# A change to a kernel

A Trainium2 kernel in raw Bass for eight cores. Each change is traced through the code before it is run; then its result is given, and at the end why.

## The inputs

From the reference program:

~~~python
kernel_name = 'mk_seq_preln_d1_jaxref_1024_330d30'
def setup_inputs(seed: int = 0):
    np.random.seed(seed)
    _w = jnp.asarray
    def _L0_attn_setup():
        import jax, jax.numpy as jnp
        import numpy as np
        KEY_DIM = 64
        key = jax.random.key(seed)
        ks = jax.random.split(key, 5)
        B, N, D, H, K, V = (2, 2048, 1024, 16, 64, 64)
        scale = 0.02
        return {'x': jax.random.normal(ks[0], (B, N, D), dtype=jnp.float32), 'query_proj': jax.random.normal(ks[1], (H, K, D), dtype=jnp.float32) * scale, 'key_proj': jax.random.normal(ks[2], (D, K), dtype=jnp.float32) * scale, 'value_proj': jax.random.normal(ks[3], (D, V), dtype=jnp.float32) * scale, 'output_proj': jax.random.normal(ks[4], (D, H, V), dtype=jnp.float32) * scale}
    _L0_attn_in = _L0_attn_setup()
    def _L0_ffn_setup():
        import jax, jax.numpy as jnp
        import numpy as np
        D_MODEL = 1024
        M = 64
        INNER = 16
        key = jax.random.key(seed)
        ks = jax.random.split(key, 9)
        def init(k, shape, fan_in):
            bound = 1.0 / np.sqrt(fan_in)
            return jax.random.uniform(k, shape, jnp.float32, -bound, bound)
        x = jax.random.normal(ks[0], (16, 4096, D_MODEL), dtype=jnp.float32)
        Win = init(ks[1], (D_MODEL, M), D_MODEL)
        bin_ = init(ks[2], (M,), D_MODEL)
        W1 = init(ks[3], (M, INNER), 1)
        b1 = init(ks[4], (M, INNER), 1)
        W2 = init(ks[5], (M, INNER), INNER)
        b2 = init(ks[6], (M,), INNER)
        Wout = init(ks[7], (M, D_MODEL), M)
        bout = init(ks[8], (D_MODEL,), M)
        return {'x': x, 'Win': Win, 'bin_': bin_, 'W1': W1, 'b1': b1, 'W2': W2, 'b2': b2, 'Wout': Wout, 'bout': bout}
    _L0_ffn_in = _L0_ffn_setup()
    _d = {
        "L0_attn_x": _L0_attn_in["x"],
        "L0_attn_query_proj": _L0_attn_in["query_proj"],
        "L0_attn_key_proj": _L0_attn_in["key_proj"],
        "L0_attn_value_proj": _L0_attn_in["value_proj"],
        "L0_attn_output_proj": _L0_attn_in["output_proj"],
        "L0_ffn_Win": _L0_ffn_in["Win"],
        "L0_ffn_bin_": _L0_ffn_in["bin_"],
        "L0_ffn_W1": _L0_ffn_in["W1"],
        "L0_ffn_b1": _L0_ffn_in["b1"],
        "L0_ffn_W2": _L0_ffn_in["W2"],
        "L0_ffn_b2": _L0_ffn_in["b2"],
        "L0_ffn_Wout": _L0_ffn_in["Wout"],
        "L0_ffn_bout": _L0_ffn_in["bout"],
    }
    _x0 = _d["L0_attn_x"]
    _d["L0_attn_x"] = jax.random.normal(jax.random.fold_in(jax.random.key(seed), 1), (4, 4096, 1024), dtype=_x0.dtype)
    del _x0
    return _d
~~~

## The kernel

This version passes the check below. Parts that the changes do not touch are left out, as marked.

~~~python
import contextlib
import math
import numpy as np
import ml_dtypes
import concourse.bass as bass
import concourse.mybir as mybir
from concourse.bass_utils import run_bass_kernel_spmd
from concourse.alu_op_type import AluOpType as ALU
F32 = mybir.dt.float32
BF16 = mybir.dt.bfloat16
AF = mybir.ActivationFunctionType
D = 1024
DCH = 8
NOWN = 2048
NFULL = 4096
NHP = 8
NK = 4
NTW = 512
NTILES = 32
# ... lines 20 to 23 left out
SEGS = [(0, hp, 4 * sl, 4 * sl + 4) for sl in range(2) for hp in range(4)]
# ... lines 25 to 28 left out
OFFS = [[] if k == 0 else [(2 * o + 1) * 16 // OFF[k][i] for o in range(OFF[k][i])] for k, i, _, _ in SEGS]
CHUNKS = [[c for c in range(a, b) if c not in OFFS[s]] for s, (_, _, a, b) in enumerate(SEGS)]
OFF_TILES = [(s, o) for s in range(len(SEGS)) for o in range(len(OFFS[s]))]
OFF_NO = {t: j for j, t in enumerate(OFF_TILES)}
SEG_AT = [0]
for _c in CHUNKS:
    SEG_AT.append(SEG_AT[-1] + len(_c))
NG = SEG_AT[-1]
SEG_OF = [s for s in range(len(SEGS)) for _ in CHUNKS[s]]
NE = 6
# ... lines 39 to 44 left out
def last_part(s):
    return SEGS[s][3] == 32
def queries_of(s):
    k, i, a, b = SEGS[s]
    return [("Q", k, c) for c in ([i] if k < LAST else [2 * (i % 4), 2 * (i % 4) + 1])]
def pv_at(s, r):
    d = 1 if SEGS[s][0] == 0 else 2
    if r < d:
        return []
    if r < 3 * d:
        return list(range(3 * (r - d), 3 * (r - d) + 3))
    return [2 * r, 2 * r + 1]
def phase_a_order():
    def slab(s):
        return [("tr", i, 0) for i in range(4 * s, 4 * s + 4)] + [("K", s, 0)]
# ... lines 60 to 67 stand in the diff
QUERIES_IN = [[], [], [], [], [0, 1, 2], [3], [4, 5], [6, 7]]
def output_parts(b):
    op = [[("op", 4 * b + t, h) for h in range(2)] for t in range(4)]
    fo = [("fo", 4 * b + t, h) for t in range(4) for h in range(2)]
    return op + [[], [("s2", b, 0)], fo[0:4], fo[4:8]]
def later_order():
    o = []
    for p in range(24):
# ... lines 76 to 87 left out
        at = SEG_AT[len(SEGS) - 24 + p]
        o += [(at + 26 * n // len(uses), u) for n, u in enumerate(uses)]
    return o + [(NG, ("ot", LAST, NHP - 1))]
USES = phase_a_order()
USE_NO = {u: n for n, u in enumerate(USES)}
def needs(u):
    kind, a, b = u
    if kind == "Q":
        return [("onr", 8 * (a - 2) + b + 1 if a >= 2 else 0)]
    if kind == "E":
        return [("sev", max(USE_NO.get(q, 1 << 20) for q in queries_of(OFF_TILES[a][0])) + 1)]
    if kind == "ot":
        return [("onr", 8 * a + b + 1)]
    if kind in ("op", "oq"):
        return [("otd", heads_of(a) + 1)]
    if kind == "s2":
        return [("trd", NTILES + GROUPS[a][-1] + 1)]
    if kind == "fo":
        return [("g2c", GROUP_OF[a] + 1)]
    return []
# ... lines 108 to 111 left out
def heads_moved(n):
    k = 8 * LAST
    return 16 * (n // 2 + 1) if n < k else 16 * (k // 2) + 32 * ((n - k) // 2 + 1)
class Dry:
# ... lines 116 to 157 stand in the diff
            else:
                return None
# ... lines 160 to 248 stand in the diff
    x_oth = nc.dram_tensor("x_oth", [NOWN, D], F32, kind="ExternalInput").ap()
    wq_d = nc.dram_tensor("wq", [NHP, 128, DCH * 128], F32, kind="ExternalInput").ap()
    wk_d = nc.dram_tensor("wk", [128, DCH * 64], F32, kind="ExternalInput").ap()
# ... lines 252 to 255 left out
    w1p_d = nc.dram_tensor("w1p", [128, 8], F32, kind="ExternalInput").ap()
    b1p_d = nc.dram_tensor("b1p", [128, 8], F32, kind="ExternalInput").ap()
    w2p_d = nc.dram_tensor("w2p", [128, 8], F32, kind="ExternalInput").ap()
    bin2_d = nc.dram_tensor("bin2", [128, 1], F32, kind="ExternalInput").ap()
# ... lines 260 to 269 left out
    with st:
# ... lines 271 to 279 left out
        wkb = sbuf("wkb", [128, DCH, 128], BF16)
# ... lines 281 to 286 left out
        w1p = sbuf("w1p_s", [128, 8], F32)
        b1p = sbuf("b1p_s", [128, 8], F32)
        b1adj = sbuf("b1adj", [128, 8], F32)
        w2p = sbuf("w2p_s", [128, 8], F32)
        bin2 = sbuf("bin2_s", [128, 1], F32)
# ... lines 292 to 301 left out
        ot = sbuf("ot", [128, 2, NHP, NTW], BF16)
# ... lines 303 to 305 left out
        oacc = sbuf("oacc", [128, NHP, 2, 260], F32)
        zrec = sbuf("zrec", [128, 2, 2, 4, 1], F32)
        on = sbuf("on", [128, 2, 4, 128], BF16)
# ... lines 309 to 325 left out
        osum = obk[:, :].rearrange("p (h x) -> p h x", h=2)[:, :, 0:260]
        idl = sem("ident_load")
        small = sem("small_loads")
# ... lines 329 to 331 left out
        wkl, wvl, wpl, winl, woutl = (sem(n + "_load") for n in ("wk", "wv", "wp", "win", "wout"))
# ... lines 333 to 340 left out
        b1s = sem("b1adj_set")
        bns = sem("bn_stats")
        agg = sem("ln_aggr")
        nrm = sem("normed")
        sev = sem("side_evac")
        oev = sem("o_evac")
        rcp = sem("z_recip")
        onr = sem("o_normed")
        ffn = sem("ffn_op")
        gac = sem("g_accum")
        g2c = sem("g2_cast")
        pol = sem("poly_step")
        exv = sem("exped_by_dve")
# ... lines 354 to 367 left out
        smd = sem("side_mm")
        wkd = sem("wk_doubled")
# ... lines 370 to 376 left out
        pvd = sem("pv_mm")
        epv = sem("off_pv_mm")
        trl = [sem(f"tile_transposed{q}") for q in range(4)]
        otl = [sem(f"heads_transposed{q}") for q in range(2)]
# ... lines 381 to 389 left out
        def wait_ev(e, n):
            if n >= 0:
                e.wait_ge(sev, n + 1)
# ... lines 393 to 399 left out
        def pe_side(te, note, choose=None):
            for n in range(len(USES) + (2 * len(OFF_TILES) + len(later_order()) if choose else 0)):
                while n == len(USES) and choose() is None:
                    yield "later"
                kind, a, b = USES[n]
# ... lines 405 to 417 stand in the diff
                    parts = [(0, 3), (3, 4)] if a == 1 else [(0, 4)]
                    for t0, t1 in parts:
                        tr = USE_NO["tr", 4 * a + t1 - 1, 0]
# ... lines 421 to 465 stand in the diff
                    for c in range(4):
                        r = te.transpose(view[:, c * 128:(c + 1) * 128], on[:, b % 2, c, :], identb[:])
                elif kind in ("op", "oq"):
# ... lines 469 to 475 stand in the diff
                    te.wait_ge(otl[done % 2], heads_moved(done))
# ... lines 477 to 488 stand in the diff
                    for t in GROUPS[a]:
# ... lines 490 to 502 stand in the diff
                    te.wait_ge(g2c, gi + 1)
                    r = te.matmul(bank[:], g2b[:, t * 128:(t + 1) * 128],
                                  woutb[:, b * 512:(b + 1) * 512], start=True, stop=True)
                r.then_inc(smd, 1)
                note("smd", n + 1)
        def pv_half(te, s, h):
            k, hp, a, b = SEGS[s]
# ... lines 510 to 528 left out
        def ln_stats_a(v, li):
            q = li % 4
            wait_x(v, li)
            v.bn_stats(lnst[:, q, 0:6], xt(li)[:, 0:512])
        def ln_stats_b(v, li):
            q = li % 4
            v.bn_stats(lnst[:, q, 6:12], xt(li)[:, 512:1024]).then_inc(bns, 1)
            v.wait_ge(bns, li + 1)
            v.bn_aggr(lnmv[:, q, :], lnst[:, q, :]).then_inc(agg, 1)
        def ln_stats(v, li):
            ln_stats_a(v, li)
            ln_stats_b(v, li)
        def ln_norm(v, li):
            q = li % 4
            v.wait_ge(rsd, li + 1)
            if 4 <= li < 8:
                v.wait_ge(ptr, li - 3)
            elif li < NTILES + 4:
                if li >= 8:
                    v.wait_ge(smd, USE_NO["tr", li - 4, 0] + 1)
            else:
                v.wait_ge(trl[q], 16 * ((li - NTILES) // 4))
# ... lines 551 to 584 stand in the diff
                        v.wait_ge(onr, 8)
                    elif b == 0 and a >= 2:
                        v.wait_ge(exv, a - 1)
                    v.tensor_scalar(ez_i[a % 2][:, b * 512:(b + 1) * 512], bank[:],
                                    (127 - POLY_SHIFT) * 2.0 ** 23, 0.0, op0=ALU.add,
                                    op1=ALU.max).then_inc(sev, 1)
                elif kind == "tr":
                    v.tensor_copy(r1t[:, slab_buf(a // 4), :, (a % 4) * 128:(a % 4 + 1) * 128],
                                  bank[:, :].bitcast(BF16).rearrange("p (j t) -> p j t", t=128)
                                  ).then_inc(sev, 1)
                elif kind == "K":
                    v.tensor_scalar(k2t[:, a * 512:(a + 1) * 512], bank[:], SCORE_SCALE, None,
                                    op0=ALU.mult).then_inc(sev, 1)
# ... lines 598 to 613 left out
                elif kind == "s2":
                    w = 128 * len(GROUPS[a])
                    v.wait_ge(g2c, a)
                    v.tensor_copy(s2sb[:, 0:w], bank[:, 0:w]).then_inc(sev, 1)
                else:
                    t = a % 4
                    xh = xbuf[:, t, b * 512:(b + 1) * 512]
                    v.tensor_tensor(xh, xh, bank[:], op=ALU.add).then_inc(sev, 1)
                    note("sev", n + 1)
                    yield [], 75
                    v.wait_ge(sev, n + 1)
                    if a == 0 and b == 0:
# ... lines 626 to 656 stand in the diff
                    if p:
                        yield [], 75
                        v.wait_ge(ffn, f + 2 * p + 2)
                    if p == 1:
                        v.scalar_tensor_tensor(ga, hr[0][:, 0:w], b2h[:], hh, op0=ALU.add,
                                               op1=ALU.add).then_inc(gac, 1)
                    elif 1 < p < 7:
                        v.wait_ge(gac, 6 * a + p - 1)
                        v.tensor_tensor(ga, gb, hh, op=ALU.add).then_inc(gac, 1)
                    elif p == 7:
                        v.wait_ge(gac, 6 * a + 6)
                        v.tensor_tensor(g2b[:, 0:w], gb, hh, op=ALU.add).then_inc(g2c, 1)
                note("g2c", a + 1)
# ... lines 670 to 676 stand in the diff
                                op1=ALU.bitwise_or).then_inc(pol, 1)
                yield [], 75
                v.tensor_scalar(z_i, z_i, -0x800000, None, op0=ALU.bitwise_and).then_inc(pol, 1)
                yield [], 117
                v.wait_ge(pol, 5 * j + 1)
                v.scalar_tensor_tensor(eu, em, POLY[0], em, op0=ALU.add, op1=ALU.mult).then_inc(pol, 1)
                yield [], 117
                v.scalar_tensor_tensor(ew, em, POLY[2], em, op0=ALU.add, op1=ALU.mult).then_inc(pol, 1)
                yield [], 130
                v.wait_ge(pol, 5 * j + 4)
                v.scalar_tensor_tensor(ew, ew, POLY[3], z, op0=ALU.add, op1=ALU.mult).then_inc(pol, 1)
                yield [("epv", j - NE + 1)], 132
                v.wait_ge(pol, 5 * j + 5)
                if j >= NE:
                    v.wait_ge(epv, j - NE + 1)
# ... lines 692 to 699 stand in the diff
        block = st.enter_context(nc.Block())
        @block.tensor
        def _(te):
            gen = pe_side(te, lambda *a: None)
            next(gen)
            te.wait_ge(idl, 16)
            for step in range(5):
                if step < 4:
                    te.wait_ge(nrm, step + 1)
                    if step >= 2:
                        te.wait_ge(pta, step - 1)
# ... lines 711 to 729 left out
                if i == 0:
                    te.wait_ge(wkd, 1)
                if i >= 2:
                    te.wait_ge(kev, i - 1)
                for j in range(DCH):
                    r = te.matmul(kbank[i % 2], wkb[:, j, :], r1t[:, 0, j, i * 128:(i + 1) * 128],
# ... lines 736 to 742 stand in the diff
                if g + 2 < NG:
                    s = SEG_OF[g + 2]
                    k, hp, a, b = SEGS[s]
                    r = g + 2 - SEG_AT[s]
                    if r == 0 and s > 0:
                        wait_ev(te, max(USE_NO.get(q, -1) for q in queries_of(s)))
                    if s == 0:
                        te.wait_ge(kev, min(r + 2, 4))
                    elif k == 0 and hp == 0 and (a + r) % 4 == 0:
                        wait_ev(te, USE_NO["K", (a + r) // 4, 0])
                    if g >= 0:
                        te.wait_ge(ex, g + 1)
                    mc = CHUNKS[s][r]
                    for hh in range(2):
                        mm = te.matmul(sps[g % 2][:, hh * 512:(hh + 1) * 512],
                                       k2t[64 * hh:64 * hh + 64, mc * 128:(mc + 1) * 128],
                                       queries(k, hp, hh), start=True, stop=True)
# ... lines 760 to 766 stand in the diff
                    for h in pv_at(s, g - SEG_AT[s]):
                        if h == 0 and s > 0:
                            before = SEGS[s - 1]
                            if before[0] == 0:
                                te.wait_ge(oev, s)
                            else:
                                te.wait_ge(onr, 8 * before[0] + before[1] + 1)
                        if k == 0 and hp == 0 and h % 8 == 0:
                            wait_ev(te, USE_NO["V", (a + h // 2) // 4, 0])
# ... lines 776 to 782 stand in the diff
                for h in range(2):
                    for c in (NHP - 2, NHP - 1):
                        r = te.matmul(sps[t % 2][:, h * 512:(h + 1) * 512],
                                      ot[:, LAST % 2, c, t % 4 * 128:(t % 4 + 1) * 128],
# ... lines 787 to 806 left out
            te.wait_ge(g2c, len(GROUPS))
            for t in GROUPS[-1]:
                for h in range(2):
# ... lines 810 to 846 stand in the diff
                          side[1][:, :].bitcast(BF16).rearrange("p (j t) -> p j t", t=128)).then_inc(ptv, 1)
            v.wait_ge(qmm, 1)
# ... lines 849 to 873 stand in the diff
                v.tensor_tensor(xbuf[:, t % 4, :], xbuf[:, t % 4, :], sps[t % 2][:], op=ALU.add).then_inc(xad, 1)
                v.wait_ge(xad, n + 1)
                ln_stats(v, li)
                ln_norm(v, li)
# ... lines 878 to 880 left out
            for p in range(8):
                v.wait_ge(rel, p + 1)
                dst = g2b[:, 256:512] if p == 7 else gacc[p % 2][:, 0:256]
                if p == 0:
                    v.tensor_scalar(dst, zt[p % 4], w2p[:, p:p + 1], b2h[:], op0=ALU.mult,
                                    op1=ALU.add).then_inc(gtl, 1)
                else:
                    v.wait_ge(gtl, p)
                    v.scalar_tensor_tensor(dst, zt[p % 4], w2p[:, p:p + 1], gacc[(p + 1) % 2][:, 0:256],
                                           op0=ALU.mult, op1=ALU.add).then_inc(g2c if p == 7 else gtl, 1)
            for t in GROUPS[-1]:
                for h in range(2):
                    v.wait_ge(fot, 2 * (t - GROUPS[-1][0]) + h + 1)
                    xh = xbuf[:, t % 4, h * 512:(h + 1) * 512]
                    v.tensor_tensor(xh, xh, sps[t % 2][:, h * 512:(h + 1) * 512], op=ALU.add).then_inc(oad, 1)
        @block.scalar
# ... lines 897 to 910 stand in the diff
                    sc.activation(k2t[:, i * 128:(i + 1) * 128], kbank[i % 2], AF.Copy,
                                  scale=SCORE_SCALE).then_inc(kev, 1)
            for g in range(NG):
                sc.wait_ge(smm, g + 1)
                sc.activation(ptu[:, g % NPT, :], sps[g % 2][:], AF.Exp,
                              scale=0.125 / SCORE_SCALE).then_inc(ex, 1)
            sc.wait_ge(rtt, 1)
            sc.activation(r2t[:, :, 256:384], side[0][:, :].bitcast(BF16).rearrange("p (j t) -> p j t", t=128),
                          AF.Copy).then_inc(rta, 1)
            sc.wait_ge(s2t, 1)
# ... lines 921 to 936 left out
        def _(e):
            e.dma_start(wkb[:, :, 0:64], wk_d.rearrange("p (j m) -> p j m", m=64)).then_inc(wkl, 16)
# ... lines 939 to 943 left out
            e.wait_ge(pset, 1)
            for i in range(NTILES):
# ... lines 946 to 952 stand in the diff
                    e.dma_start(woutb[:], wout_d).then_inc(woutl, 16)
                if i >= 24:
                    c = i - 24
                    e.wait_ge(nrm, 8)
# ... lines 957 to 1029 left out
def host_prep(inputs):
# ... lines 1031 to 1046 left out
    wq = Wq.transpose(2, 0, 1).reshape(DCH, 128, NHP, 128)
# ... lines 1048 to 1079 left out
~~~

## The check

Each version is built for the chip and then run in the instruction-level simulator with its race detector on. The run must end, and the outputs must be finite and agree with the reference within bounds. A version can fail by a data race, a semaphore race, a deadlock, NaN or inf, wrong values, a read of memory that it has not written, or a refusal by the build. The simulator fills memory that was never written with NaN and refuses most reads of bytes that still belong to an earlier tile. The race detector takes semaphore waits and drains, with what follows from them, as order. Queue order serves between TensorE's matmuls and transposes, except in the row-tile case below; on another engine it does not order a compute instruction's write after an earlier compute instruction's read, whatever the distance. It also counts as data races, when nothing orders them, two engines on one PSUM bank and 32-partition quadrant, reads included; two matmuls from different row tiles of one tiling mode into one bank and quadrant; and two Pool instructions in which different Q7 cores both read or both write the same 16 partitions, the cores being counted from each operand's start partition. A wait on an engine's compute instruction covers its earlier compute instructions. Most reads of SBUF or PSUM bytes last written under another tensor's name are refused, padding included.

## Change 1, to the kernel above

~~~diff
--- before.py
+++ after.py
@@ -60,8 +60,7 @@
     def q(k, *chunks):
         return [("Q", k, c) for c in chunks]
     tr = slab(1)
-    o = [("V", 0, 0)] + q(0, 1) + tr[:1] + q(0, 2) + tr[1:2] + q(0, 3) + tr[2:3] + q(0, 4) + tr[3:]
-    o += [("V", 1, 0)] + q(0, 5, 6, 7)
+    o = [("V", 0, 0)] + q(0, 1, 2) + tr[:2] + q(0, 3) + tr[2:] + q(0, 4) + [("V", 1, 0)] + q(0, 5, 6, 7)
     for s in range(2, NSLAB):
         o += slab(s) + [("V", s, 0)]
     return o + q(1, *range(NHP))
@@ -116,42 +115,75 @@
     def wait_ge(self, *a, **k):
         return self
     then_inc = matmul = transpose = tensor_copy = tensor_scalar = tensor_tensor = wait_ge
-    scalar_tensor_tensor = bn_stats = bn_aggr = wait_ge
+    scalar_tensor_tensor = bn_stats = bn_aggr = reciprocal = wait_ge
 SLOT = 92
-FIRST_SLOT = 140
+EXPED = 117
+SCORED = 49
 SCORES = 22
-SWITCH = 20
+SWITCH = 10
 HALF = 12
 PIECE = 22
-PE_LAG = 10
-TR_LAG = 6
+MARGIN = 4
+SEEN_PE = 25
+SEEN = 35
+RSTD = 125
+MOVED = {"trd": 560, "otd": 420}
+LOADED = 700
 PATIENCE = (30, 8)
 URGENT = 20
+AT_FIRST = {"pe": 2100, "dve": 2200}
+LOADS = {("x", 4): 1650, ("x", 5): 1900, ("x", 6): 2150, ("x", 7): 2400, ("x", 8): 2900, ("x", 9): 3100,
+         ("x", 10): 3300, ("x", 11): 3500}
+LOADS.update({("wq", c): 2000 + 250 * c for c in range(1, NHP)})
 def pace(pe_side, dve_sides):
-    at = {}
+    at = dict(LOADS)
     moves = []
-    now = [-2]
-    pe_lag = dve_lag = 0
+    clock = dict(AT_FIRST)
+    slot = [-2]
+    mode = ["whole"]
+    exp_at = {-2: -1 << 20, -1: -1 << 20}
     others = later_order()
     off_at = {}
     done = {"epv": 0, "E": 0}
-    def note(name, value, later=0):
-        at[name, value] = now[0] + later + (dve_lag / SLOT if name in ("sev", "exv", "nrm", "agg") else 0)
-        if name in ("trd", "otd"):
+    order = []
+    def note(name, value, by="dve"):
+        t = clock[by]
+        if by == "pe":
+            t += SEEN_PE
+        elif name in ("opd", "s2d", "ezd"):
+            t += 12
+        elif name == "agg":
+            t += RSTD
+        else:
+            t += SEEN + MOVED.get(name, 0)
+        at[name, value] = t
+        if name in MOVED:
             moves.append((name, value - 1))
-    def ok(need, lag):
-        return all(v <= 0 or at.get((name, v), 1 << 30) <= now[0] - lag for name, v in need)
+        if name == "nrm" and 4 <= value - 1 < NTILES - 4 and value + 3 >= 12:
+            at["x", value + 3] = t + LOADED
+    def ready_at(need):
+        t = 0
+        for name, v in need:
+            if v > 0:
+                if (name, v) not in at:
+                    return None
+                t = max(t, at[name, v])
+        return t
+    def ok(need, t):
+        r = ready_at(need)
+        return r is not None and r <= t
     def choose():
-        j = done["E"]
+        j, t = done["E"], clock["pe"]
         if USES[-1][0] == "E" and USES[-1][2] == 0:
             u = ("E", j, 1)
             done["E"] += 1
         else:
-            waiting = j - sum(at.get(("exv", i + 1), 1 << 30) <= now[0] + 1 for i in range(j))
-            tile = (j < len(OFF_TILES) and waiting < 2 and j - done["epv"] < NE and ok([("onr", 8)], 0)
-                    and ok(needs(("E", j, 0)), 1))
-            due = others and now[0] >= others[0][0] and ok(needs(others[0][1]), 1)
-            if tile and (not due or now[0] < others[0][0] + PATIENCE[now[0] > SEG_AT[-9]] and (waiting == 0 or USES[-1][0] != "E")):
+            waiting = j - sum(ok([("exv", i + 1)], t + SLOT) for i in range(j))
+            tile = (j < len(OFF_TILES) and waiting < 2 and j - done["epv"] < NE and ok([("onr", 8)], t)
+                    and ok(needs(("E", j, 0)), t))
+            due = others and slot[0] >= others[0][0] and ok(needs(others[0][1]), t)
+            if tile and (not due or slot[0] < others[0][0] + PATIENCE[slot[0] > SEG_AT[-9]]
+                         and (waiting == 0 or USES[-1][0] != "E")):
                 u = ("E", j, 0)
             elif due:
                 u = others.pop(0)[1]
@@ -160,89 +192,135 @@
         USE_NO[u] = len(USES)
         USES.append(u)
         return u
-    sides = {"pe": pe_side(Dry(), note, choose)}
+    sides = {"pe": pe_side(Dry(), lambda name, value: note(name, value, "pe"), choose)}
     for w, side in dve_sides.items():
         sides[w] = side(Dry(), note)
     head = {w: next(side, None) for w, side in sides.items()}
-    counts = {(w, part): {} for w in sides for part in "svp"}
-    def ready(w, lag):
+    counts = {part: {} for part in "svp"}
+    def need_of(w):
         while head[w] == "later":
             head[w] = next(sides[w], None)
             if head[w] == "later":
-                return False
-        return head[w] is not None and ok(head[w] if w == "pe" else head[w][0], lag)
-    def run(w, part):
-        counts[w, part][now[0]] = counts[w, part].get(now[0], 0) + 1
+                return None
+        return None if head[w] is None else head[w][0]
+    def run_pe(part):
+        kind = head["pe"][1]
+        want = "halves" if kind == "E" else "whole"
+        clock["pe"] += PIECE + SWITCH * (mode[0] != want)
+        mode[0] = want
+        counts[part][slot[0]] = counts[part].get(slot[0], 0) + 1
+        head["pe"] = next(sides["pe"], None)
+    def run_dve(w):
+        clock["dve"] = max(clock["dve"], ready_at(head[w][0])) + head[w][1]
+        order.append(w)
         head[w] = next(sides[w], None)
-    MADE_BY = {"smd": "pe", "sev": "ev", "exv": "po", "agg": "ln", "nrm": "ln", "g2c": "ff"}
+    def play_dve(until):
+        while True:
+            due = [j for j in range(done["epv"], len(OFF_TILES)) if ("exv", j + 1) not in at
+                   and SEG_AT[OFF_TILES[j][0] + 1] - slot[0] < URGENT]
+            can = []
+            for w in dve_sides:
+                need = need_of(w)
+                t = None if need is None else ready_at(need)
+                if t is not None:
+                    can.append((max(t, clock["dve"]), w))
+            if not can:
+                return
+            t = min(can)[0] if len(can) == 1 else min(c[0] for c in can)
+            if t > until:
+                return
+            can = [w for s, w in can if s <= t]
+            if "ff" in can and "po" in can and due and len(order) % 2:
+                can.remove("ff")
+            run_dve(can[0])
+    MADE_BY = {"smd": "pe", "sev": "ev", "exv": "po", "agg": "ln", "nrm": "ln", "g2c": "ff", "oev": "oo",
+               "onr": "oo"}
     def force(want, part):
-        n = 0
         for name, v in want:
             while v > 0 and (name, v) not in at:
+                play_dve(clock["pe"])
+                if (name, v) in at:
+                    break
                 w = MADE_BY.get(name, "ev")
-                ready(w, 0)
-                assert head[w] not in (None, "later"), (name, v, now, w)
-                n += force(head[w] if w == "pe" else head[w][0], part)
+                w = "l0" if w == "ln" and v <= NTILES else w
+                need = need_of(w)
+                assert need is not None, (name, v, slot, w)
+                force(need, part)
                 if (name, v) not in at:
-                    run(w, part)
-                    n += w == "pe"
-        return n
-    for g in range(-2, NG + 1):
-        now[0] = g
-        slot = SLOT if g >= 16 else FIRST_SLOT
-        forced = 0
+                    if w == "pe":
+                        clock["pe"] = max(clock["pe"], ready_at(need))
+                        run_pe(part)
+                    else:
+                        run_dve(w)
+            if v > 0 and part:
+                clock["pe"] = max(clock["pe"], at[name, v]) if MADE_BY.get(name) != "pe" else clock["pe"]
+    def wanted(g):
+        s = SEG_OF[g]
+        mc = CHUNKS[s][g - SEG_AT[s]]
+        want = [("sev", USE_NO[q] + 1) for q in queries_of(s) if q != ("Q", 0, 0)]
+        return want + [("sev", USE_NO.get(("K", mc // 4, 0), -1) + 1)]
+    for g in range(-2, NG):
+        slot[0] = g
         if g + 2 < NG:
-            s = SEG_OF[g + 2]
-            mc = CHUNKS[s][g + 2 - SEG_AT[s]]
-            want = [("sev", USE_NO[q] + 1) for q in queries_of(s) if q != ("Q", 0, 0)]
-            want.append(("sev", USE_NO.get(("K", mc // 4, 0), -1) + 1))
+            want = wanted(g + 2)
             if g == -2:
                 want.append(("sev", USE_NO["V", 0, 0] + 1))
-            forced += force(want, "s")
-        ends = [s for s in range(len(SEGS)) if g == SEG_AT[s + 1]]
-        for s in ends:
-            if last_part(s):
-                note("onr", 8 * SEGS[s][0] + SEGS[s][1] + 1)
-                note("otd", 8 * SEGS[s][0] + SEGS[s][1] + 1, TR_LAG)
-            dve_lag += 110 if last_part(s) else 75
-        if g < 0 or g >= NG:
-            continue
-        s = SEG_OF[g]
-        r, n = g - SEG_AT[s], len(CHUNKS[s])
-        halves = pv_at(s, r)
-        want = [("sev", USE_NO["V", CHUNKS[s][h // 2] // 4, 0] + 1) for h in halves]
-        off = [j for j in range(done["epv"], len(OFF_TILES)) if OFF_TILES[j][0] == s]
-        if off and not (6 <= r and ok([("exv", off[0] + 1)], 1) or r >= n - 1 - len(off)):
-            off = []
-        off_at[g] = off[:1]
-        forced += force(want + [("exv", j + 1) for j in off[:1]], "v")
-        for j in off[:1]:
-            note("epv", j + 1)
-            done["epv"] += 1
-        pe_lag = min(pe_lag + PIECE * forced, PE_LAG)
-        t = SCORES + HALF * (len(halves) + 2 * len(off[:1])) + (SWITCH if halves or forced else 0)
-        switch = 0 if halves or forced else SWITCH
-        while ready("pe", 0.5):
-            if pe_lag + t + switch + PIECE - slot > PE_LAG:
+            force(want, "s")
+            clock["pe"] = max(clock["pe"] + SWITCH * (mode[0] != "halves"), exp_at[g] + EXPED)
+            exp_at[g + 2] = max(exp_at[g + 1] + SLOT, clock["pe"] + SCORED)
+            clock["pe"] += SCORES
+            mode[0] = "halves"
+        if g >= 0:
+            s = SEG_OF[g]
+            r, n = g - SEG_AT[s], len(CHUNKS[s])
+            halves = pv_at(s, r)
+            want = [("sev", USE_NO["V", CHUNKS[s][h // 2] // 4, 0] + 1) for h in halves]
+            if 0 in halves and s > 0:
+                want.append(("oev", s) if SEGS[s - 1][0] == 0 else ("onr", 8 * SEGS[s - 1][0] + SEGS[s - 1][1] + 1))
+            play_dve(clock["pe"])
+            off = [j for j in range(done["epv"], len(OFF_TILES)) if OFF_TILES[j][0] == s]
+            if off and not (6 <= r and ok([("exv", off[0] + 1)], clock["pe"]) or r >= n - 1 - len(off)):
+                off = []
+            off_at[g] = off[:1]
+            force(want + [("exv", j + 1) for j in off[:1]], "v")
+            if halves:
+                clock["pe"] = max(clock["pe"], exp_at[g] + EXPED) + SWITCH * (mode[0] != "whole")
+                mode[0] = "whole"
+            clock["pe"] += HALF * (len(halves) + 2 * len(off[:1]))
+            for j in off[:1]:
+                note("epv", j + 1, "pe")
+                done["epv"] += 1
+            if g + 1 == SEG_AT[s + 1]:
+                note("pvd", s + 1, "pe")
+        while True:
+            limit = exp_at[g + 2] + SLOT - SCORED - MARGIN if g + 2 in exp_at else 1 << 40
+            play_dve(clock["pe"])
+            need = need_of("pe")
+            if need is None:
                 break
-            run("pe", "p")
-            t += switch + PIECE
-            switch = 0
-        pe_lag = max(0, pe_lag + t - slot)
-        room = slot + (20 if g + 1 in SEG_AT else 115)
-        due = [j for j in range(done["epv"], len(OFF_TILES)) if ("exv", j + 1) not in at
-               and SEG_AT[OFF_TILES[j][0] + 1] - g < URGENT]
-        for w in dve_sides:
-            while not (w == "ff" and due and g % 2) and ready(w, 1) and dve_lag + head[w][1] <= room:
-                dve_lag += head[w][1]
-                run(w, "p")
-        dve_lag = max(0, dve_lag - slot)
-    now[0] = NG + TR_LAG
-    while ready("pe", -TR_LAG) or ready("ev", -TR_LAG):
-        w = "pe" if ready("pe", -TR_LAG) else "ev"
-        head[w] = next(sides[w], None)
-    assert not others and all(head[w] in (None, "later") for w in sides), (others, head)
-    return counts, moves, off_at
+            open_end = g + 3 < NG and ready_at(wanted(g + 3)) is None
+            t = ready_at(need)
+            if t is None:
+                play_dve(limit)
+                t = ready_at(need)
+                if t is None:
+                    break
+            whole = head["pe"][1] != "E"
+            start = max(clock["pe"], t)
+            end = start + PIECE + SWITCH * (mode[0] != ("whole" if whole else "halves")) + SWITCH * whole
+            if g + 3 < NG and not open_end:
+                limit = max(limit, ready_at(wanted(g + 3)) - 2)
+            if end > limit and not (open_end and start <= clock["pe"]):
+                break
+            clock["pe"] = start
+            run_pe("p")
+    slot[0] = NG
+    while others or any(need_of(w) is not None for w in sides):
+        clock["pe"] += SLOT
+        play_dve(clock["pe"])
+        if need_of("pe") is not None and ok(need_of("pe"), clock["pe"]):
+            head["pe"] = next(sides["pe"], None)
+    return counts, moves, off_at, order, exp_at
 def build_nc():
     nc = bass.Bass("TRN2", target_bir_lowering=False)
     x_own = nc.dram_tensor("x_own", [NOWN, D], F32, kind="ExternalInput").ap()
@@ -405,13 +483,13 @@
                 bank = side[n % 2]
                 free = ("sev", n - 1)
                 if kind == "tr":
-                    yield [free, ("nrm", a + 1)]
+                    yield [free, ("nrm", a + 1)], kind
                     wait_ev(te, n - 2)
                     te.wait_ge(nrm, a + 1)
                     view = bank[:, :].bitcast(BF16)
                     for j in range(DCH):
                         if j == 4:
-                            yield []
+                            yield [], kind
                         r = te.transpose(view[:, j * 128:(j + 1) * 128],
                                          r1u[:, a % 4, j * 128:(j + 1) * 128], identb[:])
                 elif kind == "K":
@@ -421,45 +499,45 @@
                         cols = slice(128 * t0, 128 * t1)
                         for j in range(DCH):
                             if j == 0:
-                                yield [free, ("sev", tr + 1)]
+                                yield [free, ("sev", tr + 1)], kind
                                 wait_ev(te, n - 2)
                                 wait_ev(te, tr)
                             elif j % (4 if t1 - t0 == 1 else 1) == 0:
-                                yield []
+                                yield [], kind
                             r = te.matmul(bank[:, cols], wkb[:, j, :], r1t[:, slab_buf(a), j, cols],
                                           start=(j == 0), stop=(j == DCH - 1))
                 elif kind == "V":
-                    yield [free]
+                    yield [free], kind
                     if a == 0:
                         te.wait_ge(wvl, 16)
                     wait_ev(te, n - 2)
                     for sl in range(4):
                         if sl:
-                            yield []
+                            yield [], kind
                         for j in range(DCH):
                             r = te.matmul(bank[:, sl * 64:(sl + 1) * 64],
                                           r1t[:, slab_buf(a), j, sl * 128:(sl + 1) * 128],
                                           wvb[:, j, :], start=(j == 0), stop=(j == DCH - 1))
                 elif kind == "Q":
-                    yield [free] + needs(USES[n])
+                    yield [free, ("wq", b if a == 0 else 0)] + needs(USES[n]), kind
                     if a == 0:
                         te.wait_ge(wql[b], 16)
                     wait_ev(te, n - 2)
                     for j in range(DCH):
                         if j:
-                            yield []
+                            yield [], kind
                         r = te.matmul(bank[:], wqb[:, b, j, :], r1t[:, a, j, :],
                                       start=(j == 0), stop=(j == DCH - 1))
                 elif kind == "E":
                     seg, o = OFF_TILES[a]
-                    yield [free] + needs(USES[n])
+                    yield [free] + needs(USES[n]), kind
                     wait_ev(te, n - 2)
                     wait_ev(te, max(USE_NO[q] for q in queries_of(seg)))
                     c = OFFS[seg][o]
                     r = te.matmul(bank[:], k2t[64 * b:64 * b + 64, c * 128:(c + 1) * 128],
                                   queries(SEGS[seg][0], SEGS[seg][1], b), start=True, stop=True)
                 elif kind == "ot":
-                    yield [free] + needs(USES[n])
+                    yield [free] + needs(USES[n]), kind
                     wait_ev(te, n - 2)
                     te.wait_ge(onr, 8 * a + b + 1)
                     view = bank[:, :].bitcast(BF16)
@@ -469,7 +547,7 @@
                     blk, t = a // 4, a % 4
                     heads = NHP if kind == "op" else NHP - 2
                     done = heads_of(a)
-                    yield [free] + needs(USES[n])
+                    yield [free] + needs(USES[n]), kind
                     if a == 0 and b == 0:
                         te.wait_ge(wpl, 16 * DCH)
                     wait_ev(te, n - 2)
@@ -477,12 +555,12 @@
                     te.wait_ge(otl[1 - done % 2], heads_moved(done - 1))
                     for c in range(heads):
                         if c:
-                            yield []
+                            yield [], kind
                         r = te.matmul(bank[:], ot[:, blk % 2, c, t * 128:(t + 1) * 128],
                                       wpb[:, c, b * 512:(b + 1) * 512],
                                       start=(c == 0), stop=(c == heads - 1))
                 elif kind == "s2":
-                    yield [free] + needs(USES[n])
+                    yield [free] + needs(USES[n]), kind
                     if a == 0:
                         te.wait_ge(winl, 16)
                     wait_ev(te, n - 2)
@@ -490,13 +568,13 @@
                         te.wait_ge(trl[t % 4], 16 * (t // 4 + 1))
                     for j in range(DCH):
                         if j:
-                            yield []
+                            yield [], kind
                         w = 128 * len(GROUPS[a])
                         r = te.matmul(bank[:, 0:w], winb[:, j, :], r2t[:, j, 0:w],
                                       start=(j == 0), stop=(j == DCH - 1))
                 else:
                     gi, t = GROUP_OF[a], a % 4
-                    yield [free] + needs(USES[n])
+                    yield [free] + needs(USES[n]), kind
                     if a == 0 and b == 0:
                         te.wait_ge(woutl, 16)
                     wait_ev(te, n - 2)
@@ -551,34 +629,19 @@
             v.tensor_scalar(r1u[:, q, :], xt(li), lnmv[:, q, 0:1], rstd[:, q, :],
                             op0=ALU.subtract, op1=ALU.mult).then_inc(nrm, 1)
         def evac_side(v, note):
-            stats = norms = 4
             for n in range(len(USES) + 2 * len(OFF_TILES) + len(later_order())):
                 while n >= len(USES):
                     if len(USE_NO) == len(phase_a_order()) + 2 * len(OFF_TILES) + len(later_order()):
                         return
                     yield "later"
                 kind, a, b = USES[n]
-                ahead = [u[1] for u in USES[n:n + 4] if u[0] == "tr" and n]
-                while ahead and stats <= ahead[-1]:
-                    yield [], 70
-                    ln_stats_a(v, stats)
-                    yield [], 90
-                    ln_stats_b(v, stats)
-                    stats += 1
-                    note("agg", stats)
-                ahead = [u[1] for u in USES[n:n + 2] if u[0] == "tr" and n]
-                while ahead and norms <= ahead[-1]:
-                    yield [("agg", norms + 1)], 82
-                    ln_norm(v, norms)
-                    norms += 1
-                    note("nrm", norms)
                 bank = side[n % 2]
                 need = [("smd", n + 1)]
                 if kind == "E":
                     need += [("onr", 8), ("exv", a - 1)]
                 elif kind == "s2":
                     need += [("g2c", a)]
-                yield need, 42 if kind in ("V", "ot") else 70
+                yield need, 36 if kind in ("V", "ot") else 62
                 v.wait_ge(smd, n + 1)
                 if kind == "E":
                     if b == 0 and a == 0:
@@ -626,31 +689,47 @@
                         v.wait_ge(boutl, 16)
                     v.tensor_tensor(xh, xh, boutbc[:, b * 512:(b + 1) * 512], op=ALU.add).then_inc(bad, 1)
                 note("sev", n + 1)
-                note((kind, a, b), 1, -1)
+                if kind in ("op", "s2", "E") and (kind == "s2" or b == 1):
+                    note({"op": "opd", "s2": "s2d", "E": "ezd"}[kind], a + 1)
+        def key_norm_side(v, note):
+            for li in range(4, NTILES):
+                yield [("x", li)], 62
+                ln_stats_a(v, li)
+                yield [], 96
+                ln_stats_b(v, li)
+                note("agg", li + 1)
+                yield [("agg", li + 1), ("smd", USE_NO["tr", li - 4, 0] + 1 if li >= 8 else 0)], 76
+                ln_norm(v, li)
+                note("nrm", li + 1)
         def norm_side(v, note):
             for a in range(GROUPS[-1][0]):
                 li = NTILES + a
-                yield [(("op", a, 1), 1)], 70
+                yield [("opd", a + 1)], 62
                 v.wait_ge(sev, USE_NO["op", a, 1] + 1)
                 ln_stats_a(v, li)
-                yield [], 90
+                yield [], 96
                 ln_stats_b(v, li)
                 note("agg", li + 1)
-                yield [("agg", li + 1)], 82
+                yield [("agg", li + 1)], 76
                 ln_norm(v, li)
-                note("trd", li + 1, TR_LAG)
+                note("trd", li + 1)
         def ffn_side(v, note):
             for a in range(len(GROUPS) - 1):
                 w, f = 128 * len(GROUPS[a]), 16 * a
                 for p in range(8):
-                    yield [(("s2", a, 0), 1)], 60
+                    yield [("s2d", a + 1)], 58
+                    if p == 0 and a == 0:
+                        v.wait_ge(small, 16 * 5)
+                        v.scalar_tensor_tensor(b1adj[:], w1p[:], bin2[:], b1p[:], op0=ALU.mult,
+                                               op1=ALU.add).then_inc(b1s, 1)
+                        v.wait_ge(b1s, 1)
                     if p == 0:
                         v.wait_ge(sev, USE_NO["s2", a, 0] + 1)
                     z, hh = hz[p % 2][:, 0:w], hr[p % 2][:, 0:w]
                     ga, gb = gacc[p % 2][:, 0:w], gacc[(p + 1) % 2][:, 0:w]
                     v.tensor_scalar(z, s2sb[:, 0:w], w1p[:, p:p + 1], b1adj[:, p:p + 1],
                                     op0=ALU.mult, op1=ALU.add).then_inc(ffn, 1)
-                    yield [], 60
+                    yield [], 58
                     v.wait_ge(ffn, f + 2 * p + 1)
                     v.tensor_scalar(hh, z, 0.0, w2p[:, p:p + 1], op0=ALU.max,
                                     op1=ALU.mult).then_inc(ffn, 1)
@@ -670,7 +749,7 @@
         def poly_side(v, note):
             for j in range(len(OFF_TILES)):
                 z, z_i = ez[j % 2], ez_i[j % 2]
-                yield [(("E", j, 1), 1)], 75
+                yield [("ezd", j + 1)], 75
                 v.wait_ge(sev, USE_NO["E", j, 1] + 1)
                 v.wait_ge(exv, j) if j else None
                 v.tensor_scalar(em_i, z_i, 0x7FFFFF, 0x3F800000, op0=ALU.bitwise_and,
@@ -692,8 +771,36 @@
                 v.scalar_tensor_tensor(peb[:, j % NE, :], eu, POLY[1], ew, op0=ALU.add,
                                        op1=ALU.mult).then_inc(exv, 1)
                 note("exv", j + 1)
-        counts, moves, off_at = pace(pe_side, {"ev": evac_side, "ln": norm_side, "ff": ffn_side,
-                                               "po": poly_side})
+        def out_side(v, note):
+            for s, (k, hp, a, b) in enumerate(SEGS):
+                yield [("pvd", s + 1)], 62 if k == 0 else 0
+                v.wait_ge(pvd, s + 1)
+                if k == 0:
+                    if a == 0:
+                        v.tensor_copy(oacc[:, hp], osum).then_inc(oev, 1)
+                    else:
+                        v.tensor_tensor(oacc[:, hp], oacc[:, hp], osum, op=ALU.add).then_inc(oev, 1)
+                note("oev", s + 1)
+                if last_part(s):
+                    yield [], 110
+                    n = 8 * k + hp
+                    src = oacc[:, hp] if k == 0 else osum
+                    src = src.rearrange("p h (c e) -> p h c e", e=65)
+                    if k == 0:
+                        v.wait_ge(oev, s + 1)
+                    if n >= 2:
+                        v.wait_ge(otl[n % 2], heads_moved(n - 2))
+                    v.reciprocal(zrec[:, n % 2], src[:, :, :, 64:65]).then_inc(rcp, 1)
+                    v.wait_ge(rcp, n + 1)
+                    r = v.tensor_tensor(on[:, n % 2].rearrange("p c (h e) -> p h c e", h=2),
+                                        src[:, :, :, 0:64], zrec[:, n % 2].to_broadcast([128, 2, 4, 64]),
+                                        op=ALU.mult)
+                    r.then_inc(onr, 1)
+                    note("onr", n + 1)
+                    note("otd", n + 1)
+        counts, moves, off_at, order, exp_at = pace(
+            pe_side, {"oo": out_side, "ev": evac_side, "l0": key_norm_side, "ln": norm_side,
+                      "ff": ffn_side, "po": poly_side})
         def run(gen, n):
             for _ in range(n):
                 next(gen, None)
@@ -736,7 +843,7 @@
                                   start=(j == 0), stop=(j == DCH - 1))
                 r.then_inc(kmm, 1)
             for g in range(-2, NG):
-                run(gen, counts["pe", "s"].get(g, 0))
+                run(gen, counts["s"].get(g, 0))
                 if g == -2:
                     te.wait_ge(pset, 1)
                     te.wait_ge(qev, 2)
@@ -760,7 +867,7 @@
                     mm.then_inc(smm, 1)
                 else:
                     te.wait_ge(ex, g + 1)
-                run(gen, counts["pe", "v"].get(g, 0))
+                run(gen, counts["v"].get(g, 0))
                 if g >= 0:
                     s = SEG_OF[g]
                     k, hp, a, b = SEGS[s]
@@ -776,7 +883,7 @@
                         pv_half(te, s, h)
                     for j in off_at[g]:
                         pv_off(te, j)
-                run(gen, counts["pe", "p"].get(g, 0))
+                run(gen, counts["p"].get(g, 0))
             run(gen, 1 << 20)
             wait_ev(te, USE_NO["ot", LAST, NHP - 1])
             for t in GROUPS[-1]:
@@ -810,37 +917,15 @@
                     te.matmul(sps[t % 2][:, h * 512:(h + 1) * 512],
                               g2b[:, t % 4 * 128:(t % 4 + 1) * 128], woutb[:, h * 512:(h + 1) * 512],
                               start=False, stop=True).then_inc(fot, 1)
-        def o_out(v, s):
-            k, hp, a, b = SEGS[s]
-            v.wait_ge(pvd, s + 1)
-            if k == 0:
-                if a == 0:
-                    v.tensor_copy(oacc[:, hp], osum).then_inc(oev, 1)
-                else:
-                    v.tensor_tensor(oacc[:, hp], oacc[:, hp], osum, op=ALU.add).then_inc(oev, 1)
-            if last_part(s):
-                n = 8 * k + hp
-                src = oacc[:, hp] if k == 0 else osum
-                src = src.rearrange("p h (c e) -> p h c e", e=65)
-                if k == 0:
-                    v.wait_ge(oev, s + 1)
-                if n >= 2:
-                    v.wait_ge(otl[n % 2], heads_moved(n - 2))
-                v.reciprocal(zrec[:, n % 2], src[:, :, :, 64:65]).then_inc(rcp, 1)
-                v.wait_ge(rcp, n + 1)
-                r = v.tensor_tensor(on[:, n % 2].rearrange("p c (h e) -> p h c e", h=2),
-                                    src[:, :, :, 0:64], zrec[:, n % 2].to_broadcast([128, 2, 4, 64]),
-                                    op=ALU.mult)
-                r.then_inc(onr, 1)
         @block.vector
         def _(v):
             ln_stats(v, 0)
             ln_stats(v, 1)
             ln_norm(v, 0)
+            ln_stats(v, 2)
             ln_norm(v, 1)
-            ln_stats(v, 2)
+            ln_stats(v, 3)
             ln_norm(v, 2)
-            ln_stats(v, 3)
             ln_norm(v, 3)
             v.wait_ge(ptr, 4)
             v.tensor_copy(r1t[:, 0, :, 384:512],
@@ -849,25 +934,13 @@
             v.tensor_copy(qt[:, 0, 0, 0:384], obk[:, 512:896]).then_inc(qev, 1)
             v.wait_ge(qmm, 2)
             v.tensor_copy(qt[:, 0, 0, 384:512], qbank[3]).then_inc(qev, 1)
-            evac, norm, ffns, poly = (f(v, lambda *a: None) for f in (evac_side, norm_side, ffn_side,
-                                                                      poly_side))
-            def side_work(g, part):
-                run(evac, counts["ev", part].get(g, 0))
-                run(norm, counts["ln", part].get(g, 0))
-                run(ffns, counts["ff", part].get(g, 0))
-                run(poly, counts["po", part].get(g, 0))
-            for gen in (evac, norm, ffns, poly):
+            sides = {"oo": out_side(v, lambda *a: None), "ev": evac_side(v, lambda *a: None),
+                     "l0": key_norm_side(v, lambda *a: None), "ln": norm_side(v, lambda *a: None),
+                     "ff": ffn_side(v, lambda *a: None), "po": poly_side(v, lambda *a: None)}
+            for gen in sides.values():
                 next(gen)
-            for g in range(-2, NG + 1):
-                side_work(g, "s")
-                if g > 0 and g in SEG_AT:
-                    o_out(v, SEG_AT.index(g) - 1)
-                if g == SEG_AT[32]:
-                    v.wait_ge(small, 16 * 5)
-                    v.scalar_tensor_tensor(b1adj[:], w1p[:], bin2[:], b1p[:], op0=ALU.mult, op1=ALU.add)
-                side_work(g, "v")
-                side_work(g, "p")
-            run(evac, 1 << 20)
+            for w in order:
+                next(sides[w], None)
             for n, t in enumerate(GROUPS[-1]):
                 li = NTILES + t
                 v.wait_ge(opt, n + 1)
@@ -897,14 +970,15 @@
         def _(sc):
             sc.wait_ge(wset, 1)
             sc.activation(warm[:], warm[:], AF.Exp)
-            sc.wait_ge(wkl, 16)
-            sc.activation(wkb[:, :, 64:128], wkb[:, :, 0:64], AF.Copy).then_inc(wkd, 1)
             for step in range(5):
                 if step < 3:
                     sc.wait_ge(ptr, step + 1)
                     sc.activation(r1t[:, 0, :, step * 128:(step + 1) * 128],
                                   side[step % 2][:, :].bitcast(BF16).rearrange("p (j t) -> p j t", t=128),
                                   AF.Copy).then_inc(pta, 1)
+                if step == 0:
+                    sc.wait_ge(wkl, 16)
+                    sc.activation(wkb[:, :, 64:128], wkb[:, :, 0:64], AF.Copy).then_inc(wkd, 1)
                 i = step - 1
                 if i >= 0:
                     sc.wait_ge(kmm, i + 1)
@@ -946,7 +1020,7 @@
                 rstd_of(e, i)
                 if i == 2:
                     e.dma_start(wvb[:], wv_d.rearrange("p (j m) -> p j m", m=64)).then_inc(wvl, 16)
-                for c in {2: [1], 3: [2], 4: [3], 5: [4], 6: [5], 7: [6], 8: [7]}.get(i, []):
+                for c in {2: [1], 3: [2, 3], 4: [4], 5: [5], 6: [6], 7: [7]}.get(i, []):
                     e.dma_start(wqb[:, c], wq_d[c].rearrange("p (j m) -> p j m", m=128)).then_inc(wql[c], 16)
                 if i == 20:
                     e.dma_start(winb[:], win_d.rearrange("p (j m) -> p j m", m=128)).then_inc(winl, 16)
~~~

### Trace

1. The hunks in order.
 - `phase_a_order` reorders V, Q and slab 1 transposes on `side[n % 2]`.
 - `pace` becomes a time model with `at`, `clock` and `exp_at`, and returns one DVE `order`. `Dry` gains `reciprocal`.
 - PE yields become `(needs, kind)`.
 - `evac_side` loses the tile norms, and `key_norm_side` takes them (lnst, lnmv, r1u; bns, agg, nrm).
 - `ffn_side` now writes `b1adj` and uses `b1s`.
 - `o_out` becomes `out_side` (oacc, zrec, on; oev, rcp, onr).
 - The DVE preamble interleaves stats and norms.
 - ACT doubles `wkb` after its first copy. The wq load points move.

2. Phase A. Does any use vanish? `tr = slab(1)` has five entries: tr 4 to 7 and K 1. `tr[:2]` gives tr 4 and 5; `tr[2:]` gives tr 6, tr 7 and K 1. The list is V0, Q1, Q2, tr4, tr5, Q3, tr6, tr7, K1, Q4, V1, Q5, Q6, Q7. Nothing is lost or doubled. Every index is a position in `USES` or comes from `USE_NO`, so `wait_ev(te, n - 2)` follows the new numbering. V1 still precedes slab 2. A `tr` evacuation waits for `smd` n+1, and PE matmuls complete in program order (the Trainium skill, TensorE), so earlier reads of a reused r1t slab are complete.

3. Weight loads. Chunks 1 to 7 are issued at i = 2, 3, 3, 4, 5, 6, 7. Could Q4 wait on a load behind a tile that the DVE has not reached? Its load follows `rstd_of(e, 4)`, and tr 4, which precedes Q4, itself needs nrm 5. Q2 and Q3 follow i = 3, whose statistics are in the preamble. Q7 follows i = 7, while tr 7 already needed nrm 8. No cycle.

4. DVE preamble: stats 0, 1, norm 0, stats 2, norm 1, stats 3, norm 2, norm 3. `agg` and `nrm` still rise in tile order. Norm 2 waits `rsd` 3, after aggregation 2 and its rstd. The order is sound.

5. ACT at step 0 waits ptr 1, copies, then waits wkl 16 and increments `wkd`. PE waits `wkd` only at `i == 0`, and i is step-1 as in the ACT loop, so tile 0's transposes come first. From PE, ACT needs only ptr 1, which precedes that wait. No cycle. The copy still reads `wkb[:, :, 0:64]` after its load.

6. `key_norm_side`, trip li = 4: `ln_stats_a` writes lnst slot 0, last read by aggregation 0. Is that write-after-read ordered? Norm 0 waited `rsd` 1, which follows `agg` 1. Aggregation 4 writes lnmv slot 0 after norm 0 read it; `v.wait_ge(bns, 5)` covers the DVE's earlier instructions. r1u slot 0 is rewritten after `ptr` 1. Middle, li = 16: the need is smd of tr 12, the same wait as in `ln_norm`. Last, li = 31: x 31 is noted by nrm 28, inside `4 <= value - 1 < 28`, and x 12 by nrm 9. All x needs exist.

7. Can `ln` (li = 32) run before `l0` finishes, making bns and agg counts ambiguous? It needs `opd` 1, hence op(0,1), hence heads finished over part b == 32. Those score chunks need K of slab 7, which needs tr 31 and nrm 32. So l0 comes first.

8. `ffn_side`: at a = 0, p = 0 the code waits small 80, writes `b1adj` with an increment of `b1s`, then waits `b1s` 1. All printed reads on the DVE follow. The branch runs once in the real generator, after its priming yield. Printed lines increment b1s nowhere else; the left-out tail cannot be checked for b1adj readers, but those belong to work after this point.

9. `out_side`, s = 0: waits pvd 1, copies osum, oev 1. s = 1: PE's first pv half waits oev 1, so osum is not overwritten early. At s = 4, oacc[0] is read and written again: pvd 5 implies PE passed oev 4, so the first write is ordered. In the last part, oev s+1 precedes `reciprocal`; for k > 0 osum stays until onr 8k+hp+1, which PE waits for. The new yield lets other sides run between the halves; none writes osum, zrec or on, and the E evacuation and `poly_side`, whose scratch lies on oacc, come only after onr 8. `on` waits for otl. The last trip also fits: `order` holds both halves.

10. Deadlock between the two queues. Each DVE entry is appended only by `run_dve`, after `ready_at` is not None; PE needs are noted as its pieces are emitted. Compare needs with real waits: E evacuation has smd, onr 8 and exv a-1; s2 has g2c a; poly has ezd and epv; out has pvd; norm has agg and smd. `pvd` is noted after the halves of the segment's last slot, where PE emits them. Forced pieces go to "s" before scores or "v" before pv, matching the `run(gen, counts[...])` sites. A simulated order therefore exists that both queues follow.

11. Does `force` run a stale head? In `force`, `play_dve` runs before the piece is looked up, and in recursion only while a need is missing, so the head is likely the one tested. `("wq", c)` exists for 1 to 7, and 0 is skipped. `wanted(g + 3)` reads `USE_NO[q]` one slot earlier than before; `later_order` is partly left out, so its margin cannot be counted.

12. Tail of `pace`: the loop continues while any head has needs; PE pieces there are uncounted, yet `run(gen, 1 << 20)` emits them, and the DVE pieces are in `order`. The removed `run(evac, 1 << 20)` is thereby replaced. Last use ot(LAST, 7) needs onr of the final head, given by `out_side`.

13. DMA moves: `moves` gains entries when `trd` and `otd` are noted, in DVE program order. A transposing queue that waits for nrm or onr in that order is served in that order. Its buffer waits are left out.

14. Weighing: no printed access lacks order, and counts agree. The riskiest new access is the split osum read in `out_side`, closed by `te.wait_ge(oev, s)` and the onr wait; the residual risk is the scheduler's lookahead or left-out move waits. The forecast is a pass.

Verdict before the run: it passes the check (chance of passing: 77 in 100).

### Result

The version passed the check. It also gave the right result on a Trainium2 chip.

## Why change 1 passed

A near version deadlocked:

~~~text
DeadlockException: Deadlock detected!
simulate(): machine quiescent with 5 timeline(s) still parked — deadlock:
  Core 0: DVE waits for SP, SP waits for DVE.
  Core 0: DVE is stuck at I-13253 (EventSemaphore, just before kernel.py:721): sem_small_loads (Sem101) is 0 and must be >= 80. SP I-17504 (DMACopy, kernel.py:1073) would add 16, but comes 2 instructions after I-17502, where SP is stuck; 4 more instructions would add to it.
[cut]
~~~

From that version to this one:

~~~diff
--- before.py
+++ after.py
@@ -316,5 +316,5 @@
             run_pe("p")
     slot[0] = NG
-    while others or any(head[w] not in (None, "later") for w in sides):
+    while others or any(need_of(w) is not None for w in sides):
         clock["pe"] += SLOT
         play_dve(clock["pe"])
@@ -717,9 +717,11 @@
             for a in range(len(GROUPS) - 1):
                 w, f = 128 * len(GROUPS[a]), 16 * a
-                if a == 0:
-                    v.wait_ge(small, 16 * 5)
-                    v.scalar_tensor_tensor(b1adj[:], w1p[:], bin2[:], b1p[:], op0=ALU.mult, op1=ALU.add)
                 for p in range(8):
                     yield [("s2d", a + 1)], 58
+                    if p == 0 and a == 0:
+                        v.wait_ge(small, 16 * 5)
+                        v.scalar_tensor_tensor(b1adj[:], w1p[:], bin2[:], b1p[:], op0=ALU.mult,
+                                               op1=ALU.add).then_inc(b1s, 1)
+                        v.wait_ge(b1s, 1)
                     if p == 0:
                         v.wait_ge(sev, USE_NO["s2", a, 0] + 1)
~~~

The riskiest place is the one-time `b1adj` setup, which moved from the slot loop into `ffn_side`. The real DVE generators are primed by `for gen in sides.values(): next(gen)`, before any entry of `order` is replayed. Code ahead of a generator's first `yield` therefore executes at priming.

The near version had `v.wait_ge(small, 16 * 5)` there. DVE stopped with `sem_small_loads` at 0 against 80. SP's next increment came at I-17504, two instructions behind I-17502, where SP was stuck waiting for DVE. The SP wait's operand is not printed; likely it needs tile work that DVE had not yet emitted. The planner could not see this, because `Dry.wait_ge` returns at once.

Here the wait sits after `yield [("s2d", a + 1)], 58`, so priming stops at the yield. The body runs only when `order` reaches the first "ff" entry, after the `s2` evacuation that the need names. The kernel before the change kept the wait at `if g == SEG_AT[32]:`, deep in the loop, and that position protected it.

The deciding rules come from the code (what runs before a first yield) and from the message (the cycle). The setup also increments and waits `b1s`. The Trainium skill's Vector engine page says the DRAIN does not make a same-engine read-after-write safe. The unfenced form at this new place was not run to completion.

The trace in hindsight. The forecast was right. Step 8 decided it: the setup runs "after its priming yield", so the wait for small 80 is not met during priming. The step gave this in a clause and did not ask what a position before the yield would do; step 14 instead ranked the split `osum` read as the riskiest access. Steps 8, 11 and 13 rested partly on left-out lines: other `b1adj` readers, the full `later_order`, and the transposing queues' buffer waits. The pass settles those doubts for this version in the simulator, and the correct chip result agrees.

To carry over. When straight-line engine code moves into a generator that is primed before its work is replayed, check which waits stand before the first `yield`, and whether the increments they need depend on work that engine has yet to emit. A dry planner whose `wait_ge` does nothing will not show the cycle.
